# A change to a kernel

A Trainium2 kernel in Tile. Each change is traced through the code before it is run; then its result is given, and at the end why.

## The inputs

From the reference program:

~~~python
kernel_name = 'mk_macaron_d1_jaxref_r8_b4f904'
~~~

The reference program's inputs, by name, type and shape:

~~~text
L0_attn_u: float32 [8, 512, 128]
L0_attn_WA: float32 [128, 128]
L0_attn_WB: float32 [128, 128]
L0_attn_WAf: float32 [128, 128]
L0_attn_WBf: float32 [128, 128]
L0_attn_w1: float32 [1, 128]
L0_attn_w2: float32 [1, 128]
L0_attn_b: float32 [1]
L0_attn_Wc: float32 [1, 128]
L0_ffn_centroids: float32 [64, 128]
L0_ffn_expert_biases: float32 [64]
L0_ffn_Ws_up: float32 [128, 64]
L0_ffn_Ws_down: float32 [64, 128]
L0_ffn_W_up: float32 [64, 128, 64]
L0_ffn_W_down: float32 [64, 64, 128]
~~~

## The kernel

This version passes the check below.

~~~python
from contextlib import ExitStack
import concourse.bass as bass
import concourse.tile as tile
from concourse import mybir
from concourse.masks import make_identity
from concourse._compat import with_exitstack
F32 = mybir.dt.float32
AF = mybir.ActivationFunctionType
ALU = mybir.AluOpType
AX = mybir.AxisListType
P = 128
EPS_LN = 1e-5
EPS_W = 1e-8
LOWEST = -3.4028234663852886e38
GROUP = 4
SCALE_LAG = 16
DOWN_LAG = 19
CW_BUFS = 4
@with_exitstack
def macaron_kernel(
    ctx: ExitStack,
    tc: tile.TileContext,
    x: bass.AP,
    wb: bass.AP,
    wbf: bass.AP,
    w1: bass.AP,
    w2: bass.AP,
    b: bass.AP,
    centroids: bass.AP,
    expert_biases: bass.AP,
    ws_up: bass.AP,
    ws_down: bass.AP,
    w_up: bass.AP,
    w_down: bass.AP,
    out: bass.AP,
):
    nc = tc.nc
    B, T, D = x.shape
    E, _, F = w_up.shape
    NT = T // P
    NP = E // 2
    NG = NP // GROUP
    D1 = D + 1
    assert D == P and 2 * F == P and NP % GROUP == 0
    const = ctx.enter_context(tc.tile_pool(name="const", bufs=1))
    resid = ctx.enter_context(tc.tile_pool(name="resid", bufs=1))
    norm = ctx.enter_context(tc.tile_pool(name="norm", bufs=2))
    route = ctx.enter_context(tc.tile_pool(name="route", bufs=2))
    small = ctx.enter_context(tc.tile_pool(name="small", bufs=4))
    cwp = ctx.enter_context(tc.tile_pool(name="cwp", bufs=CW_BUFS))
    hid = ctx.enter_context(tc.tile_pool(name="hid", bufs=DOWN_LAG + 3))
    dram = ctx.enter_context(tc.tile_pool(name="dram", bufs=2, space=bass.MemoryType.DRAM))
    ps_up = ctx.enter_context(tc.tile_pool(name="ps_up", bufs=4, space=bass.MemoryType.PSUM))
    ps_y = ctx.enter_context(tc.tile_pool(name="ps_y", bufs=2, space=bass.MemoryType.PSUM))
    ps_m = ctx.enter_context(tc.tile_pool(name="ps_m", bufs=2, space=bass.MemoryType.PSUM))
    ctx.enter_context(tc.manual_schedule())
    xs = [
        resid.tile([P, NT, D], F32, tag=f"x{s}", name=f"x{s}") for s in range(B)
    ]
    ident = const.tile([P, P], F32, name="ident")
    make_identity(nc, ident)
    minus_half = const.tile([P, NT], F32, name="minus_half")
    nc.gpsimd.memset(minus_half, -0.5)
    first = const.tile([P, P], F32, name="first")
    last = const.tile([P, P], F32, name="last")
    nc.gpsimd.memset(first, 0.0)
    nc.gpsimd.memset(last, 0.0)
    nc.gpsimd.tensor_copy(first[:, 0:1], ident[:, 0:1])
    nc.gpsimd.tensor_copy(last[:, P - 1 : P], ident[:, P - 1 : P])
    warm = const.tile([P, 1], F32, name="warm")
    nc.scalar.activation(warm, ident[:, 0:1], AF.Silu)
    def load_x(s):
        nc.sync.dma_start(out=xs[s], in_=x[s].rearrange("(n p) d -> p n d", p=P))
    wup = const.tile([P, E, F], F32, name="wup")
    wdn = const.tile([P, NP, D], F32, name="wdn")
    wsup = const.tile([P, F], F32, name="wsup")
    wsdn = const.tile([F, D], F32, name="wsdn")
    cent = const.tile([E, D], F32, name="cent")
    bias_bc = const.tile([P, E], F32, name="bias_bc")
    wb_sb = const.tile([D, D], F32, name="wb_sb")
    wbf_sb = const.tile([D, D], F32, name="wbf_sb")
    w12 = const.tile([P, 2, D], F32, name="w12")
    w12c = const.tile([D, 2], F32, name="w12c")
    b_bc = const.tile([P, 1], F32, name="b_bc")
    def load_up(e0, e1):
        nc.sync.dma_start(
            out=wup[:, e0:e1, :], in_=w_up[e0:e1].rearrange("e d f -> d e f")
        )
    def load_down(e0, e1):
        nc.sync.dma_start(
            out=wdn[:, e0 // 2 : e1 // 2, :],
            in_=w_down[e0:e1].rearrange("(q two) f d -> (two f) q d", two=2),
        )
    load_x(0)
    nc.sync.dma_start(out=cent, in_=centroids)
    nc.sync.dma_start(out=wsup, in_=ws_up)
    load_up(0, E // 8)
    nc.sync.dma_start(out=bias_bc, in_=expert_biases.partition_broadcast(P))
    load_up(E // 8, E // 4)
    load_up(E // 4, E // 2)
    load_up(E // 2, E)
    nc.sync.dma_start(out=wsdn, in_=ws_down)
    load_down(0, E // 4)
    load_x(1)
    for e0 in range(E // 4, E, E // 4):
        load_down(e0, e0 + E // 4)
    for s in range(2, B):
        load_x(s)
    nc.sync.dma_start(out=wb_sb, in_=wb)
    nc.sync.dma_start(out=wbf_sb, in_=wbf)
    nc.sync.dma_start(out=w12[:, 0, :], in_=w1[0].partition_broadcast(P))
    nc.sync.dma_start(out=w12[:, 1, :], in_=w2[0].partition_broadcast(P))
    with nc.allow_non_contiguous_dma(reason="two columns, once"):
        nc.sync.dma_start(out=w12c[:, 0:1], in_=w1.rearrange("o d -> d o"))
        nc.sync.dma_start(out=w12c[:, 1:2], in_=w2.rearrange("o d -> d o"))
    nc.sync.dma_start(out=b_bc, in_=b.partition_broadcast(P))
    def transposed(dst, src, rows):
        ps = ps_m.tile([P, 512], F32, tag="m", name="turn_ps")
        nc.tensor.transpose(ps[:, :rows], src, ident[:rows, :rows])
        nc.scalar.copy(dst, ps[:, :rows])
    cent_t = const.tile([P, E], F32, name="cent_t")
    transposed(cent_t, cent, E)
    mix_b = const.tile([P, D1], F32, name="mix_b")
    mix_bf = const.tile([P, D1], F32, name="mix_bf")
    half_b = const.tile([P, 1], F32, name="half_b")
    def make_mix():
        for k, (dst, src) in enumerate(((mix_b, wb_sb), (mix_bf, wbf_sb))):
            transposed(dst[:, :D], src, D)
            ps = ps_m.tile([P, 512], F32, tag="m", name="gate_ps")
            nc.tensor.matmul(
                ps[:, 0:1], lhsT=src, rhs=w12c[:, k : k + 1], start=True, stop=True
            )
            nc.scalar.copy(dst[:, D:D1], ps[:, 0:1])
            yield
        nc.scalar.mul(half_b, b_bc, 0.5)
    def stats(src, name):
        st = small.tile([P, NT, nc.vector.BN_STATS_DIM], F32, tag="st", name=f"st_{name}")
        mv = small.tile([P, NT, nc.vector.BN_AGGR_DIM], F32, tag="mv", name=f"mv_{name}")
        for j in range(NT):
            nc.vector.bn_stats(st[:, j, :], src[:, j, :])
        for j in range(NT):
            nc.vector.bn_aggr(mv[:, j, :], st[:, j, :])
        rstd = small.tile([P, NT], F32, tag="rstd", name=f"rstd_{name}")
        nc.gpsimd.tensor_scalar(rstd, mv[:, :, 1], EPS_LN, None, ALU.add)
        nc.gpsimd.tensor_tensor(rstd, rstd, minus_half, ALU.pow)
        return mv, rstd
    def normed(src, mv, rstd, width, name):
        u = norm.tile([P, NT, width], F32, tag=f"u{width}", name=f"u_{name}")
        for j in range(NT):
            nc.vector.tensor_scalar(
                u[:, j, :D],
                src[:, j, :],
                mv[:, j, 0:1],
                rstd[:, j : j + 1],
                ALU.subtract,
                ALU.mult,
            )
        return u
    def turned(src, name):
        ps = ps_m.tile([P, 512], F32, tag="m", name=f"ps_{name}")
        for j in range(NT):
            nc.tensor.transpose(ps[:, j * P : (j + 1) * P], src[:, j, :D], ident)
        return ps
    def mix(s):
        xt = xs[s]
        mv, rstd = stats(xt, f"mix{s}")
        yield
        u = normed(xt, mv, rstd, D1, f"mix{s}")
        for k, j in ((0, 0), (1, NT - 1)):
            ew = norm.tile([P, D], F32, tag="ew", name=f"ew{s}_{k}")
            nc.vector.tensor_tensor(ew, u[:, j, :D], w12[:, k, :], ALU.mult)
            nc.vector.tensor_reduce(u[:, j, D:D1], ew, AX.X, ALU.add)
        yield
        yield
        ps = turned(u, f"mixt{s}")
        ut = norm.tile([P, T + 1], F32, tag="mixt", name=f"mixt{s}")
        nc.gpsimd.memset(ut[:, 0:1], 0.0)
        nc.gpsimd.memset(ut[:, T : T + 1], 0.0)
        nc.scalar.copy(ut[:, 1:T], ps[:, 1:T])
        yield
        yield
        gam = small.tile([P, NT], F32, tag="gam", name=f"gam{s}")
        halves = []
        for half in range(NT // 2):
            pfb = ps_m.tile([P, 2, D1], F32, tag="m", name=f"pfb{s}_{half}")
            halves.append(pfb)
            for k in range(2):
                j = 2 * half + k
                edge = j == 0
                if edge:
                    nc.tensor.matmul(
                        pfb[:, k, :], lhsT=first, rhs=u[:, j, :], start=True, stop=False
                    )
                nc.tensor.matmul(
                    pfb[:, k, :],
                    lhsT=ut[:, j * P : (j + 1) * P],
                    rhs=mix_b,
                    start=not edge,
                    stop=False,
                )
                edge = j == NT - 1
                nc.tensor.matmul(
                    pfb[:, k, :],
                    lhsT=ut[:, j * P + 1 : (j + 1) * P + 1],
                    rhs=mix_bf,
                    start=False,
                    stop=not edge,
                )
                if edge:
                    nc.tensor.matmul(
                        pfb[:, k, :], lhsT=last, rhs=u[:, j, :], start=False, stop=True
                    )
            nc.scalar.activation(
                gam[:, 2 * half : 2 * half + 2],
                pfb[:, :, D],
                AF.Tanh,
                bias=half_b,
                scale=0.5,
            )
            yield
        sg = small.tile([P, NT], F32, tag="sg", name=f"sg{s}")
        nc.vector.tensor_scalar(sg, gam, 0.5, 0.5, ALU.mult, ALU.add)
        rest = small.tile([P, NT], F32, tag="rest", name=f"rest{s}")
        nc.vector.tensor_scalar(rest, gam, -0.5, 0.5, ALU.mult, ALU.add)
        for j in range(NT):
            nc.vector.scalar_tensor_tensor(
                xt[:, j, :],
                halves[j // 2][:, j % 2, :D],
                sg[:, j : j + 1],
                xt[:, j, :],
                ALU.mult,
                ALU.add,
            )
        yield
        for j in range(NT):
            nc.vector.scalar_tensor_tensor(
                xt[:, j, :], u[:, j, :D], rest[:, j : j + 1], xt[:, j, :], ALU.mult, ALU.add
            )
        yield
    items = [(layer, s) for layer in range(2) for s in range(B)]
    uts = {}
    cw_ts = {}
    cw_tiles = {}
    def load_cw(g):
        i, q = divmod(g, NG)
        t = cwp.tile([P, GROUP, T], F32, tag="cw", name=f"cw{g}")
        rows = cw_ts[i][2 * GROUP * q : 2 * GROUP * (q + 1), :].rearrange(
            "(g two) t -> two g t", two=2
        )
        for e in range(2):
            nc.sync.dma_start(
                out=t[e * F : (e + 1) * F, :, :], in_=rows[e].partition_broadcast(F)
            )
        cw_tiles[g] = t
    def prep(i):
        layer, s = items[i]
        if layer == 1:
            yield from mix(s)
        mv, rstd = stats(xs[s], f"f{i}")
        yield
        u = normed(xs[s], mv, rstd, D, f"f{i}")
        yield
        yield
        ps = turned(u, f"ft{i}")
        ut = norm.tile([P, T], F32, tag="ut", name=f"ut{i}")
        nc.scalar.copy(ut, ps)
        uts[i] = ut
        yield
        pa = ps_m.tile([P, NT, E], F32, tag="m", name=f"pa{i}")
        for j in range(NT):
            nc.tensor.matmul(
                pa[:, j, :], lhsT=ut[:, j * P : (j + 1) * P], rhs=cent_t, start=True, stop=True
            )
        yield
        biased = route.tile([P, NT, E], F32, tag="biased", name=f"biased{i}")
        nc.vector.tensor_tensor(
            biased, pa, bias_bc.unsqueeze(1).to_broadcast([P, NT, E]), ALU.add
        )
        sig = route.tile([P, NT, E], F32, tag="rsig", name=f"rsig{i}")
        nc.scalar.activation(sig, pa, AF.Sigmoid)
        top = route.tile([P, NT, 8], F32, tag="top", name=f"top{i}")
        left = route.tile([P, NT, E], F32, tag="left", name=f"left{i}")
        for j in range(NT):
            nc.vector.max(top[:, j, :], biased[:, j, :])
        yield
        for j in range(NT):
            nc.vector.match_replace(left[:, j, :], top[:, j, :], biased[:, j, :], LOWEST)
        yield
        cw = route.tile([P, NT, E], F32, tag="cw", name=f"cwtok{i}")
        nc.vector.tensor_tensor(left, left, biased, ALU.not_equal)
        nc.vector.tensor_tensor(cw, sig, left, ALU.mult)
        yield
        tot = small.tile([P, NT], F32, tag="tot", name=f"tot{i}")
        nc.vector.tensor_reduce(tot, cw, AX.X, ALU.add)
        nc.vector.tensor_scalar(tot, tot, EPS_W, None, ALU.add)
        inv = small.tile([P, NT], F32, tag="inv", name=f"inv{i}")
        nc.vector.reciprocal(inv, tot)
        nc.vector.tensor_tensor(
            cw, cw, inv.unsqueeze(2).to_broadcast([P, NT, E]), ALU.mult
        )
        yield
        yield
        pc = ps_m.tile([P, 512], F32, tag="m", name=f"pc{i}")
        for j in range(NT):
            nc.tensor.transpose(pc[:E, j * P : (j + 1) * P], cw[:, j, :], ident)
        cw_sb = route.tile([E, T], F32, tag="cw_sb", name=f"cw_sb{i}")
        nc.scalar.copy(cw_sb, pc[:E, :])
        cw_t = dram.tile([E, T], F32, tag="cw_t", name=f"cw_t{i}")
        nc.sync.dma_start(out=cw_t, in_=cw_sb)
        cw_ts[i] = cw_t
    def finish(i, yt):
        layer, s = items[i]
        po = ps_m.tile([P, NT, D], F32, tag="m", name=f"po{i}")
        for j in range(NT):
            nc.tensor.transpose(po[:, j, :], yt[:, j * P : (j + 1) * P], ident)
        nc.vector.tensor_tensor(xs[s], po, xs[s], ALU.add)
        if layer == 1:
            nc.sync.dma_start(out=out[s].rearrange("(n p) d -> p n d", p=P), in_=xs[s])
    NB = NP + 1
    hs = {}
    ys = {}
    later = {}
    def up(n):
        i, blk = divmod(n, NB)
        rows = F if blk == 0 else P
        ph = ps_up.tile([P, T], F32, tag="ph", name=f"ph{n}")
        if blk == 0:
            w = wsup
        else:
            pair = blk - 1
            w = wup[:, 2 * pair : 2 * pair + 2, :].rearrange("d e f -> d (e f)")
        nc.tensor.matmul(ph[:rows, :], lhsT=w, rhs=uts[i], start=True, stop=True)
        h = hid.tile([P, T], F32, tag="h", name=f"h{n}")
        nc.scalar.activation(h[:rows, :], ph[:rows, :], AF.Silu)
        hs[n] = h
    def scale(n):
        i, blk = divmod(n, NB)
        if blk == 0:
            return
        q, g = divmod(blk - 1, GROUP)
        group = i * NG + q
        h = hs[n]
        nc.vector.tensor_tensor(h, h, cw_tiles[group][:, g, :], ALU.mult)
        if g == GROUP - 1:
            cw_tiles.pop(group)
            if group + CW_BUFS < len(items) * NG:
                load_cw(group + CW_BUFS)
    def down(n):
        i, blk = divmod(n, NB)
        if blk == 0:
            ys[i] = ps_y.tile([P, T], F32, tag="y", name=f"y{i}")
            w, h = wsdn, hs.pop(n)[:F, :]
        else:
            w, h = wdn[:, blk - 1, :], hs.pop(n)
        nc.tensor.matmul(ys[i], lhsT=w, rhs=h, start=blk == 0, stop=blk == NB - 1)
        if blk == NB - 1:
            yt = norm.tile([P, T], F32, tag="yt", name=f"yt{i}")
            nc.scalar.mul(yt, ys.pop(i), 0.5)
            later[n + 2] = lambda: finish(i, yt)
    total = len(items) * NB
    coming = prep(0)
    while 0 not in uts:
        next(coming)
    mixing = make_mix()
    for n in range(total + DOWN_LAG):
        i, blk = divmod(n, NB)
        if n < total:
            if blk == 0 and i > 0:
                for _ in coming or ():
                    pass
            if i > 0 and blk == 1 or i == 0 and blk == SCALE_LAG - 2:
                for _ in coming or ():
                    pass
                if i == 0:
                    for g in range(CW_BUFS):
                        load_cw(g)
                coming = prep(i + 1) if i + 1 < len(items) else None
            up(n)
        if 0 <= n - SCALE_LAG < total:
            scale(n - SCALE_LAG)
        if n >= DOWN_LAG:
            down(n - DOWN_LAG)
        if n - DOWN_LAG in later:
            later.pop(n - DOWN_LAG)()
        if coming is not None and n < total:
            next(coming, None)
        if i == 1 and n < total:
            next(mixing, None)
    for k in sorted(later):
        later[k]()
_INS = [
    "L0_attn_u",
    "L0_attn_WB",
    "L0_attn_WBf",
    "L0_attn_w1",
    "L0_attn_w2",
    "L0_attn_b",
    "L0_ffn_centroids",
    "L0_ffn_expert_biases",
    "L0_ffn_Ws_up",
    "L0_ffn_Ws_down",
    "L0_ffn_W_up",
    "L0_ffn_W_down",
]
_OUTS = [((8, 512, 128), "float32")]
def kernel(**inputs):
    import numpy as _np
    import concourse.bacc as _bacc
    import concourse.tile as _tile
    from concourse import mybir as _mybir
    from concourse.bass_utils import run_bass_kernel_spmd as _run
    nc = _bacc.Bacc("TRN2", target_bir_lowering=False, num_devices=1)
    arrays, args = {}, []
    for name in _INS:
        a = _np.ascontiguousarray(inputs[name])
        arrays[f"in_{name}_dram"] = a
        args.append(nc.dram_tensor(f"in_{name}_dram", a.shape, _mybir.dt.from_np(a.dtype), kind="ExternalInput").ap())
    for i, (shape, dtype) in enumerate(_OUTS):
        dt = _mybir.dt.from_np(_np.dtype(dtype))
        args.append(nc.dram_tensor(f"out_{i}_dram", shape, dt, kind="ExternalOutput").ap())
    with _tile.TileContext(nc) as tc:
        macaron_kernel(tc, *args)
    r = _run(nc, [arrays], core_ids=[0])
    return r.results[0]["out_0_dram"]
~~~

## The check

Each version is built for the chip and then run in the instruction-level simulator with its race detector on. The run must end, and the outputs must be finite and agree with the reference within bounds. A version can fail by a data race, a semaphore race, a deadlock, NaN or inf, wrong values, a read of memory that it has not written, or a refusal by the build. The simulator fills memory that was never written with NaN and refuses most reads of bytes that still belong to an earlier tile. Tile gives a tile its slot at its first write; tiles of one tag take their slots in the order in which the code first writes them, while other ready work may be reordered; a deadlock over slots is found when the kernel is built.

## Change 1, to the kernel above

~~~diff
--- before.py
+++ after.py
@@ -13,9 +13,10 @@
 EPS_W = 1e-8
 LOWEST = -3.4028234663852886e38
 GROUP = 4
-SCALE_LAG = 16
-DOWN_LAG = 19
+SCALE_LAG = 22
+DOWN_LAG = 25
 CW_BUFS = 4
+FIRST = 14
 @with_exitstack
 def macaron_kernel(
     ctx: ExitStack,
@@ -40,8 +41,9 @@
     NT = T // P
     NP = E // 2
     NG = NP // GROUP
-    D1 = D + 1
-    assert D == P and 2 * F == P and NP % GROUP == 0
+    H = T // 2
+    NH = NT // 2
+    assert D == P and 2 * F == P and E == F and NT == 4 and NP % GROUP == 0
     const = ctx.enter_context(tc.tile_pool(name="const", bufs=1))
     resid = ctx.enter_context(tc.tile_pool(name="resid", bufs=1))
     norm = ctx.enter_context(tc.tile_pool(name="norm", bufs=2))
@@ -61,20 +63,14 @@
     make_identity(nc, ident)
     minus_half = const.tile([P, NT], F32, name="minus_half")
     nc.gpsimd.memset(minus_half, -0.5)
-    first = const.tile([P, P], F32, name="first")
-    last = const.tile([P, P], F32, name="last")
-    nc.gpsimd.memset(first, 0.0)
-    nc.gpsimd.memset(last, 0.0)
-    nc.gpsimd.tensor_copy(first[:, 0:1], ident[:, 0:1])
-    nc.gpsimd.tensor_copy(last[:, P - 1 : P], ident[:, P - 1 : P])
     warm = const.tile([P, 1], F32, name="warm")
     nc.scalar.activation(warm, ident[:, 0:1], AF.Silu)
     def load_x(s):
         nc.sync.dma_start(out=xs[s], in_=x[s].rearrange("(n p) d -> p n d", p=P))
     wup = const.tile([P, E, F], F32, name="wup")
     wdn = const.tile([P, NP, D], F32, name="wdn")
-    wsup = const.tile([P, F], F32, name="wsup")
-    wsdn = const.tile([F, D], F32, name="wsdn")
+    wsl = const.tile([P, 2, 2, F], F32, name="wsl")
+    wsdn = const.tile([P, D], F32, name="wsdn")
     cent = const.tile([E, D], F32, name="cent")
     bias_bc = const.tile([P, E], F32, name="bias_bc")
     wb_sb = const.tile([D, D], F32, name="wb_sb")
@@ -93,46 +89,54 @@
         )
     load_x(0)
     nc.sync.dma_start(out=cent, in_=centroids)
-    nc.sync.dma_start(out=wsup, in_=ws_up)
+    for k in range(2):
+        nc.sync.dma_start(out=wsl[:, k, k, :], in_=ws_up)
     load_up(0, E // 8)
     nc.sync.dma_start(out=bias_bc, in_=expert_biases.partition_broadcast(P))
     load_up(E // 8, E // 4)
     load_up(E // 4, E // 2)
     load_up(E // 2, E)
-    nc.sync.dma_start(out=wsdn, in_=ws_down)
+    load_x(1)
     load_down(0, E // 4)
-    load_x(1)
-    for e0 in range(E // 4, E, E // 4):
-        load_down(e0, e0 + E // 4)
-    for s in range(2, B):
-        load_x(s)
-    nc.sync.dma_start(out=wb_sb, in_=wb)
-    nc.sync.dma_start(out=wbf_sb, in_=wbf)
-    nc.sync.dma_start(out=w12[:, 0, :], in_=w1[0].partition_broadcast(P))
-    nc.sync.dma_start(out=w12[:, 1, :], in_=w2[0].partition_broadcast(P))
-    with nc.allow_non_contiguous_dma(reason="two columns, once"):
-        nc.sync.dma_start(out=w12c[:, 0:1], in_=w1.rearrange("o d -> d o"))
-        nc.sync.dma_start(out=w12c[:, 1:2], in_=w2.rearrange("o d -> d o"))
-    nc.sync.dma_start(out=b_bc, in_=b.partition_broadcast(P))
+    load_down(E // 4, E // 2)
+    def load_rest():
+        for k in range(2):
+            nc.sync.dma_start(out=wsdn[k * F : (k + 1) * F, :], in_=ws_down)
+        load_down(E // 2, E)
+        for s in range(2, B):
+            load_x(s)
+        nc.sync.dma_start(out=wb_sb, in_=wb)
+        nc.sync.dma_start(out=wbf_sb, in_=wbf)
+        nc.sync.dma_start(out=w12[:, 0, :], in_=w1[0].partition_broadcast(P))
+        nc.sync.dma_start(out=w12[:, 1, :], in_=w2[0].partition_broadcast(P))
+        with nc.allow_non_contiguous_dma(reason="two columns, once"):
+            nc.sync.dma_start(out=w12c[:, 0:1], in_=w1.rearrange("o d -> d o"))
+            nc.sync.dma_start(out=w12c[:, 1:2], in_=w2.rearrange("o d -> d o"))
+        nc.sync.dma_start(out=b_bc, in_=b.partition_broadcast(P))
     def transposed(dst, src, rows):
         ps = ps_m.tile([P, 512], F32, tag="m", name="turn_ps")
         nc.tensor.transpose(ps[:, :rows], src, ident[:rows, :rows])
         nc.scalar.copy(dst, ps[:, :rows])
-    cent_t = const.tile([P, E], F32, name="cent_t")
-    transposed(cent_t, cent, E)
-    mix_b = const.tile([P, D1], F32, name="mix_b")
-    mix_bf = const.tile([P, D1], F32, name="mix_bf")
+    turn_ps = ps_m.tile([P, 512], F32, tag="m", name="cent_ps")
+    nc.tensor.transpose(turn_ps[:, :E], cent, ident[:E, :E])
+    for k in range(2):
+        nc.scalar.copy(wsl[:, k, 1 - k, :], turn_ps[:, :E])
+    mix_b = const.tile([P, D], F32, name="mix_b")
+    mix_bf = const.tile([P, D], F32, name="mix_bf")
+    gate = const.tile([P, 2, D], F32, name="gate")
     half_b = const.tile([P, 1], F32, name="half_b")
     def make_mix():
+        nc.scalar.mul(half_b, b_bc, 0.5)
         for k, (dst, src) in enumerate(((mix_b, wb_sb), (mix_bf, wbf_sb))):
-            transposed(dst[:, :D], src, D)
-            ps = ps_m.tile([P, 512], F32, tag="m", name="gate_ps")
-            nc.tensor.matmul(
-                ps[:, 0:1], lhsT=src, rhs=w12c[:, k : k + 1], start=True, stop=True
-            )
-            nc.scalar.copy(dst[:, D:D1], ps[:, 0:1])
+            transposed(dst, src, D)
+            w_rep = norm.tile([D, P], F32, tag="w_rep", name=f"w_rep{k}")
+            nc.vector.tensor_copy(w_rep, w12c[:, k : k + 1].to_broadcast([D, P]))
             yield
-        nc.scalar.mul(half_b, b_bc, 0.5)
+            yield
+            ps = ps_m.tile([P, 512], F32, tag="m", name=f"gate_ps{k}")
+            nc.tensor.matmul(ps[:, :D], lhsT=w_rep, rhs=src, start=True, stop=True)
+            nc.scalar.copy(gate[:, k, :], ps[:, :D])
+            yield
     def stats(src, name):
         st = small.tile([P, NT, nc.vector.BN_STATS_DIM], F32, tag="st", name=f"st_{name}")
         mv = small.tile([P, NT, nc.vector.BN_AGGR_DIM], F32, tag="mv", name=f"mv_{name}")
@@ -144,11 +148,11 @@
         nc.gpsimd.tensor_scalar(rstd, mv[:, :, 1], EPS_LN, None, ALU.add)
         nc.gpsimd.tensor_tensor(rstd, rstd, minus_half, ALU.pow)
         return mv, rstd
-    def normed(src, mv, rstd, width, name):
-        u = norm.tile([P, NT, width], F32, tag=f"u{width}", name=f"u_{name}")
+    def normed(src, mv, rstd, name):
+        u = norm.tile([P, NT, D], F32, tag="u", name=f"u_{name}")
         for j in range(NT):
             nc.vector.tensor_scalar(
-                u[:, j, :D],
+                u[:, j, :],
                 src[:, j, :],
                 mv[:, j, 0:1],
                 rstd[:, j : j + 1],
@@ -159,86 +163,85 @@
     def turned(src, name):
         ps = ps_m.tile([P, 512], F32, tag="m", name=f"ps_{name}")
         for j in range(NT):
-            nc.tensor.transpose(ps[:, j * P : (j + 1) * P], src[:, j, :D], ident)
+            nc.tensor.transpose(ps[:, j * P : (j + 1) * P], src[:, j, :], ident)
         return ps
+    def dot(acc, u, w, name):
+        junk = norm.tile([P, D], F32, tag="junk", name=f"junk_{name}")
+        nc.vector.tensor_tensor_reduce(
+            out=junk,
+            in0=u,
+            in1=w,
+            scale=1.0,
+            scalar=0.0,
+            op0=ALU.mult,
+            op1=ALU.add,
+            accum_out=acc,
+        )
     def mix(s):
         xt = xs[s]
         mv, rstd = stats(xt, f"mix{s}")
         yield
-        u = normed(xt, mv, rstd, D1, f"mix{s}")
-        for k, j in ((0, 0), (1, NT - 1)):
-            ew = norm.tile([P, D], F32, tag="ew", name=f"ew{s}_{k}")
-            nc.vector.tensor_tensor(ew, u[:, j, :D], w12[:, k, :], ALU.mult)
-            nc.vector.tensor_reduce(u[:, j, D:D1], ew, AX.X, ALU.add)
-        yield
+        u = normed(xt, mv, rstd, f"mix{s}")
+        yield
+        own = small.tile([P, NT], F32, tag="own", name=f"own{s}")
+        nxt = small.tile([P, NT + 1], F32, tag="nxt", name=f"nxt{s}")
+        for j in range(NT):
+            dot(nxt[:, j : j + 1], u[:, j, :], gate[:, 1, :], f"n{s}_{j}")
+        dot(nxt[:, NT : NT + 1], u[:, NT - 1, :], w12[:, 1, :], f"nl{s}")
+        succ = dram.tile([P + 1, NT], F32, tag="succ", name=f"succ{s}")
+        with nc.allow_non_contiguous_dma(reason="a word for each token"):
+            nc.sync.dma_start(out=succ[:P, :], in_=nxt[:, :NT])
+            nc.sync.dma_start(out=succ[P : P + 1, : NT - 1], in_=nxt[0:1, 1:NT])
+            nc.sync.dma_start(out=succ[P : P + 1, NT - 1 : NT], in_=nxt[P - 1 : P, NT : NT + 1])
         yield
         ps = turned(u, f"mixt{s}")
+        for j in range(NT):
+            dot(own[:, j : j + 1], u[:, j, :], gate[:, 0, :], f"o{s}_{j}")
+        first = small.tile([P, 1], F32, tag="first", name=f"first{s}")
+        dot(first, u[:, 0, :], w12[:, 0, :], f"of{s}")
+        nc.vector.tensor_copy(own[0:1, 0:1], first[0:1, :])
         ut = norm.tile([P, T + 1], F32, tag="mixt", name=f"mixt{s}")
         nc.gpsimd.memset(ut[:, 0:1], 0.0)
         nc.gpsimd.memset(ut[:, T : T + 1], 0.0)
         nc.scalar.copy(ut[:, 1:T], ps[:, 1:T])
+        ends = small.tile([P, 2], F32, tag="ends", name=f"ends{s}")
+        nc.scalar.copy(ends, ps[:, 0 : T : T - 1])
+        yield
+        got = small.tile([P, NT], F32, tag="got", name=f"got{s}")
+        nc.sync.dma_start(out=got, in_=succ[1 : P + 1, :])
+        yield
+        pf = ps_m.tile([P, T], F32, tag="m", name=f"pf{s}")
+        nc.tensor.matmul(pf, lhsT=mix_b, rhs=ut[:, 0:T], start=True, stop=False)
+        nc.tensor.matmul(pf, lhsT=mix_bf, rhs=ut[:, 1 : T + 1], start=False, stop=True)
+        f = norm.tile([P, T], F32, tag="f", name=f"f{s}")
+        nc.scalar.copy(f, pf)
+        nc.vector.tensor_tensor(f[:, 0 : T : T - 1], f[:, 0 : T : T - 1], ends, ALU.add)
         yield
         yield
         gam = small.tile([P, NT], F32, tag="gam", name=f"gam{s}")
-        halves = []
-        for half in range(NT // 2):
-            pfb = ps_m.tile([P, 2, D1], F32, tag="m", name=f"pfb{s}_{half}")
-            halves.append(pfb)
-            for k in range(2):
-                j = 2 * half + k
-                edge = j == 0
-                if edge:
-                    nc.tensor.matmul(
-                        pfb[:, k, :], lhsT=first, rhs=u[:, j, :], start=True, stop=False
-                    )
-                nc.tensor.matmul(
-                    pfb[:, k, :],
-                    lhsT=ut[:, j * P : (j + 1) * P],
-                    rhs=mix_b,
-                    start=not edge,
-                    stop=False,
-                )
-                edge = j == NT - 1
-                nc.tensor.matmul(
-                    pfb[:, k, :],
-                    lhsT=ut[:, j * P + 1 : (j + 1) * P + 1],
-                    rhs=mix_bf,
-                    start=False,
-                    stop=not edge,
-                )
-                if edge:
-                    nc.tensor.matmul(
-                        pfb[:, k, :], lhsT=last, rhs=u[:, j, :], start=False, stop=True
-                    )
-            nc.scalar.activation(
-                gam[:, 2 * half : 2 * half + 2],
-                pfb[:, :, D],
-                AF.Tanh,
-                bias=half_b,
-                scale=0.5,
-            )
-            yield
+        nc.vector.tensor_tensor(gam, own, got, ALU.add)
+        nc.scalar.activation(gam, gam, AF.Tanh, bias=half_b, scale=0.5)
+        pb = ps_m.tile([P, NT, D], F32, tag="m", name=f"pb{s}")
+        for j in range(NT):
+            nc.tensor.transpose(pb[:, j, :], f[:, j * P : (j + 1) * P], ident)
+        yield
         sg = small.tile([P, NT], F32, tag="sg", name=f"sg{s}")
         nc.vector.tensor_scalar(sg, gam, 0.5, 0.5, ALU.mult, ALU.add)
         rest = small.tile([P, NT], F32, tag="rest", name=f"rest{s}")
         nc.vector.tensor_scalar(rest, gam, -0.5, 0.5, ALU.mult, ALU.add)
         for j in range(NT):
             nc.vector.scalar_tensor_tensor(
-                xt[:, j, :],
-                halves[j // 2][:, j % 2, :D],
-                sg[:, j : j + 1],
-                xt[:, j, :],
-                ALU.mult,
-                ALU.add,
+                xt[:, j, :], pb[:, j, :], sg[:, j : j + 1], xt[:, j, :], ALU.mult, ALU.add
             )
         yield
         for j in range(NT):
             nc.vector.scalar_tensor_tensor(
-                xt[:, j, :], u[:, j, :D], rest[:, j : j + 1], xt[:, j, :], ALU.mult, ALU.add
+                xt[:, j, :], u[:, j, :], rest[:, j : j + 1], xt[:, j, :], ALU.mult, ALU.add
             )
         yield
     items = [(layer, s) for layer in range(2) for s in range(B)]
     uts = {}
+    shared = {}
     cw_ts = {}
     cw_tiles = {}
     def load_cw(g):
@@ -258,7 +261,7 @@
             yield from mix(s)
         mv, rstd = stats(xs[s], f"f{i}")
         yield
-        u = normed(xs[s], mv, rstd, D, f"f{i}")
+        u = normed(xs[s], mv, rstd, f"f{i}")
         yield
         yield
         ps = turned(u, f"ft{i}")
@@ -266,10 +269,28 @@
         nc.scalar.copy(ut, ps)
         uts[i] = ut
         yield
+        sl = ps_m.tile([P, 2, H], F32, tag="m", name=f"sl{i}")
+        hsh = route.tile([P, H], F32, tag="hsh", name=f"hsh{i}")
+        lg = route.tile([P, H], F32, tag="lg", name=f"lg{i}")
+        for k in range(2):
+            nc.tensor.matmul(
+                sl[:, k, :],
+                lhsT=wsl[:, k, :, :].rearrange("d a f -> d (a f)"),
+                rhs=ut[:, k * H : (k + 1) * H],
+                start=True,
+                stop=True,
+            )
+            at, other = slice(k * F, (k + 1) * F), slice((1 - k) * F, (2 - k) * F)
+            nc.vector.tensor_copy(lg[other, :], sl[other, k, :])
+            nc.scalar.activation(hsh[at, :], sl[at, k, :], AF.Silu)
+        shared[i] = hsh
+        yield
         pa = ps_m.tile([P, NT, E], F32, tag="m", name=f"pa{i}")
-        for j in range(NT):
-            nc.tensor.matmul(
-                pa[:, j, :], lhsT=ut[:, j * P : (j + 1) * P], rhs=cent_t, start=True, stop=True
+        for j in range(NH):
+            nc.tensor.transpose(
+                pa[:, 2 * j : 2 * j + 2, :].rearrange("p c e -> p (c e)"),
+                lg[:, j * P : (j + 1) * P],
+                ident,
             )
         yield
         biased = route.tile([P, NT, E], F32, tag="biased", name=f"biased{i}")
@@ -300,13 +321,18 @@
         )
         yield
         yield
-        pc = ps_m.tile([P, 512], F32, tag="m", name=f"pc{i}")
-        for j in range(NT):
-            nc.tensor.transpose(pc[:E, j * P : (j + 1) * P], cw[:, j, :], ident)
-        cw_sb = route.tile([E, T], F32, tag="cw_sb", name=f"cw_sb{i}")
-        nc.scalar.copy(cw_sb, pc[:E, :])
+        pc = ps_m.tile([P, H], F32, tag="m", name=f"pc{i}")
+        for j in range(NH):
+            nc.tensor.transpose(
+                pc[:, j * P : (j + 1) * P],
+                cw[:, 2 * j : 2 * j + 2, :].rearrange("p c e -> p (c e)"),
+                ident,
+            )
+        cw_sb = route.tile([P, H], F32, tag="cw_sb", name=f"cw_sb{i}")
+        nc.scalar.copy(cw_sb, pc)
         cw_t = dram.tile([E, T], F32, tag="cw_t", name=f"cw_t{i}")
-        nc.sync.dma_start(out=cw_t, in_=cw_sb)
+        nc.sync.dma_start(out=cw_t[:, H:], in_=cw_sb[:E, :])
+        nc.sync.dma_start(out=cw_t[:, :H], in_=cw_sb[E:, :])
         cw_ts[i] = cw_t
     def finish(i, yt):
         layer, s = items[i]
@@ -316,29 +342,19 @@
         nc.vector.tensor_tensor(xs[s], po, xs[s], ALU.add)
         if layer == 1:
             nc.sync.dma_start(out=out[s].rearrange("(n p) d -> p n d", p=P), in_=xs[s])
-    NB = NP + 1
     hs = {}
     ys = {}
     later = {}
     def up(n):
-        i, blk = divmod(n, NB)
-        rows = F if blk == 0 else P
+        i, pair = divmod(n, NP)
         ph = ps_up.tile([P, T], F32, tag="ph", name=f"ph{n}")
-        if blk == 0:
-            w = wsup
-        else:
-            pair = blk - 1
-            w = wup[:, 2 * pair : 2 * pair + 2, :].rearrange("d e f -> d (e f)")
-        nc.tensor.matmul(ph[:rows, :], lhsT=w, rhs=uts[i], start=True, stop=True)
+        w = wup[:, 2 * pair : 2 * pair + 2, :].rearrange("d e f -> d (e f)")
+        nc.tensor.matmul(ph, lhsT=w, rhs=uts[i], start=True, stop=True)
         h = hid.tile([P, T], F32, tag="h", name=f"h{n}")
-        nc.scalar.activation(h[:rows, :], ph[:rows, :], AF.Silu)
+        nc.scalar.activation(h, ph, AF.Silu)
         hs[n] = h
     def scale(n):
-        i, blk = divmod(n, NB)
-        if blk == 0:
-            return
-        q, g = divmod(blk - 1, GROUP)
-        group = i * NG + q
+        group, g = divmod(n, GROUP)
         h = hs[n]
         nc.vector.tensor_tensor(h, h, cw_tiles[group][:, g, :], ALU.mult)
         if g == GROUP - 1:
@@ -346,34 +362,48 @@
             if group + CW_BUFS < len(items) * NG:
                 load_cw(group + CW_BUFS)
     def down(n):
-        i, blk = divmod(n, NB)
-        if blk == 0:
+        i, pair = divmod(n, NP)
+        if pair == 0:
             ys[i] = ps_y.tile([P, T], F32, tag="y", name=f"y{i}")
-            w, h = wsdn, hs.pop(n)[:F, :]
-        else:
-            w, h = wdn[:, blk - 1, :], hs.pop(n)
-        nc.tensor.matmul(ys[i], lhsT=w, rhs=h, start=blk == 0, stop=blk == NB - 1)
-        if blk == NB - 1:
+        nc.tensor.matmul(
+            ys[i],
+            lhsT=wdn[:, pair, :],
+            rhs=hs.pop(n),
+            start=pair == 0,
+            stop=pair == NP - 1,
+        )
+        if pair in (1, 2):
+            k = pair - 1
+            at = slice(k * F, (k + 1) * F)
+            nc.tensor.matmul(
+                ys[i][:, k * H : (k + 1) * H],
+                lhsT=wsdn[at, :],
+                rhs=shared[i][at, :],
+                start=False,
+                stop=False,
+            )
+        if pair == NP - 1:
             yt = norm.tile([P, T], F32, tag="yt", name=f"yt{i}")
             nc.scalar.mul(yt, ys.pop(i), 0.5)
             later[n + 2] = lambda: finish(i, yt)
-    total = len(items) * NB
+    total = len(items) * NP
     coming = prep(0)
-    while 0 not in uts:
+    while 0 not in shared:
         next(coming)
     mixing = make_mix()
     for n in range(total + DOWN_LAG):
-        i, blk = divmod(n, NB)
+        i, pair = divmod(n, NP)
         if n < total:
-            if blk == 0 and i > 0:
+            if pair == 0 and i > 0:
                 for _ in coming or ():
                     pass
-            if i > 0 and blk == 1 or i == 0 and blk == SCALE_LAG - 2:
+            if i > 0 and pair == 1 or i == 0 and pair == FIRST:
                 for _ in coming or ():
                     pass
                 if i == 0:
                     for g in range(CW_BUFS):
                         load_cw(g)
+                    load_rest()
                 coming = prep(i + 1) if i + 1 < len(items) else None
             up(n)
         if 0 <= n - SCALE_LAG < total:
@@ -384,7 +414,7 @@
             later.pop(n - DOWN_LAG)()
         if coming is not None and n < total:
             next(coming, None)
-        if i == 1 and n < total:
+        if i == 2 and n < total:
             next(mixing, None)
     for k in sorted(later):
         later[k]()
~~~

### Trace

**Step 1. The hunks, in order.**
- Constants: `SCALE_LAG` 22, `DOWN_LAG` 25 (`hid` gets 28 bufs), new `FIRST = 14`.
- `H = 256`, `NH = 2`; the assert gives E = F = 64, NT = 4, NP = 32, NG = 8.
- `first` and `last` constants removed.
- `wsup` becomes `wsl` [P,2,2,F]; `wsdn` becomes [P,D].
- Loads: `ws_up` into `wsl[:, k, k, :]`; the late loads move into `load_rest`; transposed centroids go into `wsl[:, k, 1-k, :]`; `make_mix` builds `gate` from `w_rep`.
- `normed` loses `width`; tag `u` is shared by `mix` and `prep`.
- New `dot` (`tensor_tensor_reduce`); `mix` rewritten with `own`, `nxt`, DRAM `succ`, `got`, `ends`, `pf`, `f`, `pb`.
- `prep`: `normed` call; new `sl`, `hsh`, `lg`; `pa` filled by transposes of `lg`.
- `pc` [P,H] filled from column pairs of `cw`; two DMAs into halves of `cw_t`.
- `up` indexes by NP, `scale` by GROUP.
- `down` adds the shared expert at pairs 1 and 2; driver uses `FIRST` and calls `load_rest`.
- `mixing` advances at `i == 2`.

**Step 2. `sl`: do ScalarE and VectorE collide?** `sl` is 2×256×4 = 2048 bytes, one bank. The tile is written by `nc.tensor.matmul`, read by `nc.vector.tensor_copy(lg[other, :], ...)` and by `nc.scalar.activation(hsh[at, :], ...)`. The Trainium skill, "PSUM — Partial Sum Buffer", says any two engines in one bank and quadrant collide. For one k, `at` and `other` are disjoint quadrant pairs. Across k, VectorE reads partitions 64–127 at k=0 and ScalarE reads them at k=1, with the k=1 matmul between. All are accesses to one tile in one bank by different engines, which Tile serializes. The second `start=True` clears bits, not data, and each matmul is its own group.

**Step 3. Contents of `lg` and `hsh`.**
- k=0: `wsl[:,0]` = [ws_up | cent_t]. Rows 0–63 are the shared hidden for tokens 0–255, rows 64–127 the logits for tokens 0–255.
- k=1: `wsl[:,1]` = [cent_t | ws_up]. Rows 0–63 are logits for tokens 256–511, rows 64–127 the shared hidden.
- So `lg[:64]` holds tokens 256–511 and `lg[64:]` tokens 0–255; `hsh[:64]` holds tokens 0–255 and `hsh[64:]` tokens 256–511.
All four quarters of `wsl` are written before the first `prep`.

**Step 4. Token order through the routing.** The transpose of `lg[:, j*128:(j+1)*128]` puts token 256+128j+p in `pa[p, 2j]` and token 128j+p in `pa[p, 2j+1]`. The routing works per (partition, slot), so the permutation is harmless inside it. The transpose back gives `pc[c*64+e, j*128+p] = cw[p, 2j+c, e]`. Rows 0–63, column t, are token 256+t, and `cw_t[:, H:]` takes `cw_sb[:E, :]`. Rows 64–127 are token t, and `cw_t[:, :H]` takes them. The permutation is undone.

**Step 5. Shared expert in `ys`.** Pair 0 has `start=True` over all 512 columns and 128 partitions, setting every bit. At pair 1, `wsdn[0:64]` with `hsh[0:64]` adds into columns 0–255; at pair 2, `wsdn[64:128]` with `hsh[64:128]` adds into 256–511. Both operands start on the same partition, and the token halves match step 3. The same page warns that TensorE writes from different row tiles into one bank collide. The row-0 matmul (K=64) and the row-64 matmul are separated by the full K=128 matmul of pair 2. The Trainium skill, "TensorE: Matmul & The Clock Gate", says matmuls start and end in program order and that a weight load overlaps in-flight matmuls only when row groups differ. The full-array matmul between them shares rows with both, so the two half tiles are not in flight together. How the race detector treats a K=64 write beside a K=128 write is not printed.

**Step 6. Lifetimes.**
- `hsh` (2 bufs): item i is read at n = 32i+26 and 32i+27. `hsh{i+2}` is written in `prep(i+2)`, which starts at 32(i+1)+1, later.
- `ut` (2 bufs): `ut{i+2}` is written after 32(i+1)+1, when all `up` of item i are emitted.
- `h`: written at n, last read at n+25; 26 live against 28.
- `ys`: `y{i}` is freed at 32i+56, `y{i+2}` is written at 32i+89.
- `u`: the `mix` tile is last read in the `rest` loop, before `prep` writes its own.
- `w_rep` k=0,1 fit two bufs; `junk` has no reader.

**Step 7. `cw_ts` lookups.** Group g is loaded at `scale(4(g-4)+3)`, loop n = 4g−13+22 = 4g+9. For g = 8i that is n = 32i+9. `prep(i)` is drained at n = 32i, so `cw_ts[i]` exists. For item 0, `load_cw(0..3)` runs at n=14, before `scale(0)` at n=22. `cw_t{i+2}` is written by 32(i+2); the last read of `cw_t{i}` is g = 8i+7, n = 32i+37. `prep(i+2)` begins at 32i+33 and reaches that DMA at least twelve yields later, after n = 32i+37.

**Step 8. `load_rest` at n=14.** First readers: `wsdn` at n=26, `wdn` pair 16 at n=41, `xs[2]` at n=33, `wb_sb`, `w12c`, `b_bc` at n=64. `make_mix` has six yields and completes within n=64..70; `mix(0)` starts in `prep(8)` at n=225. `finish(i)` for layer 0 runs at 32i+58, long before `mix(i)` at 32(i+7)+1. Every read follows its write.

**Step 9. PSUM tag `m`, two slots.** Lifetimes across yields: `ps` in `mix` is read in its own segment; `pf` likewise; `sl` likewise; `pa` and `pb` live one or two yields. `po` and the `make_mix` tiles are written and read within one call. At most one generator tile is held while another is taken, so two slots suffice.

**Step 10. `mix` arithmetic.**
- `w_rep[a,p] = w_k[a]`, so `gate[p,k,:] = Σ_a w_k[a]·W[a,:]`, the old column `src.T @ w12c` laid along the free axis.
- The old logit for token t was u[t]·g0 + u[t+1]·g1, with w1 at t=0 in place of g0 and u[T−1]·w2 at the last token.
- `own` matches, with `own[0,0]` replaced from `first`.
- `got[p,j] = succ[p+1,j]`. For p<127 this is the next token's dot. Row 128 holds `nxt[0, j+1]` for j<3 and `nxt[127, 4]` for j=3. All 129×4 words are written before `got`, ordered as accesses to a DRAM pool tile.
- `pf[d,t] = mix_b.T ut[:,t] + mix_bf.T ut[:,t+1]`, with columns 0 and 512 zero. `ps[:, 0:512:511]` picks columns 0 and 511, adding u[0] and u[511] as `first` and `last` did.
- `pb` restores token-major layout; each `scalar_tensor_tensor` has one PSUM input.

**Step 11. Space, per partition.** `const` about 71 KiB, `resid` 16, `norm` about 22, `route` about 19, `cwp` 32, `hid` 56, `small` about 2: about 218 KiB by that rough count, so each is recomputed. `const`: `wup` 16384, `wdn` 16384, `wsl` 1024, `w12` 1024, `gate` 1024, seven tiles of 512 (`ident`, `wsdn`, `cent`, `wb_sb`, `wbf_sb`, `mix_b`, `mix_bf`) 3584, `bias_bc` 256, small ones about 200: 39 KiB, not 71. `route`: five 1 KiB tags plus `hsh`, `lg`, `cw_sb` less overlap gives biased, rsig, left, cw, cw_sb, hsh, lg = 7 KiB plus `top`, doubled, 14.3 KiB. `norm`: u, mixt, f, ut, yt at 2 KiB, `junk` and `w_rep` at 0.5, doubled, 22 KiB. Total about 181 KiB against about 208. PSUM stays 4+2+2 banks.

**Step 12. Forecast.** No certain fault appears. The riskiest new accesses are the half-array matmuls into `ys[i]`, kept apart by the pair-2 full matmul. The definition of `tensor_tensor_reduce` is not printed; if its accumulator output is refused or seeded otherwise, the build or the values would fail. On the printed lines the version should pass.

Verdict before the run: it passes the check (chance of passing: 62 in 100).

### Result

The version failed with a data race.

~~~text
PsumBankConflict: PSUM bank conflict (core 0): PE WRITE(y0_404) and the earlier PE WRITE(y0_404) both use PSUM bank 4, partitions 0-31, and nothing orders them: the earlier instruction is PE instruction #51 and engine PE is only synchronized with PE instructions through #43. PSUM collision: two Tensor Engine matmuls from different row tiles (stationary operands at SBUF partitions 0 and 64, tiling mode 64x128) write the same PSUM bank quadrant (partitions 0-127 and 0-127) without ordering. The PE array runs different row tiles of one tiling mode concurrently; on trn2 this is NRT error 1004 (PSUM_COLLISION) at 4 or more fp32 columns per matmul and silently wrong sums at 1-2 columns.
Prior Instruction I-420 :  PE Matmult wait:S[DMAHW6_49]>=48 out=[dt.float32@y0_404_set:[[512, 128], [1, 256]]] in=[dt.float32@hsh0_163_set:[[256, 64], [1, 256]], dt.float32@wsdn_109_set:[[128, 64], [1, 128]]] start_tensor_calc=False stop_tensor_calc=False tile_size=(64, 128) tile_position=(0, 0)  update:S[PE_49]++1
Current Instruction I-427 :  PE Matmult wait:S[DMAHW7_49]>=48 out=[dt.float32@y0_404_set+256:[[512, 128], [1, 256]]] in=[dt.float32@hsh0_163_set+16384:[[256, 64], [1, 256]], dt.float32@wsdn_109_set+8192:[[128, 64], [1, 128]]] start_tensor_calc=False stop_tensor_calc=False tile_size=(64, 128) tile_position=(64, 0)  update:S[PE_49]++1
~~~

## Trying a fix

Bank 4 holds `y0`. Instruction I-420 is the pair-1 matmul, `wsdn[0:64]` with `hsh0[0:64]`, tile position (0, 0); I-427 is the pair-2 one at (64, 0), writing from element 256. Both cover partitions 0-127. Step 5 took the pair-2 K=128 matmul between them for a separator, but it writes without a semaphore wait on I-420: PE is synchronized only through #43, and I-420 is #51. Disjoint columns do not help within a bank and quadrant. The lines `lhsT=wsdn[at, :]` and `rhs=shared[i][at, :]` set it off. A repair has to remove the row tiles. Zeroed weight halves allow K=128 without clearing `hsh` for every item; separate PSUM tiles would need a bank, and all eight are taken. No other matmul starts at partition 64.

~~~diff
--- before.py
+++ after.py
@@ -71,5 +71,6 @@
     wdn = const.tile([P, NP, D], F32, name="wdn")
     wsl = const.tile([P, 2, 2, F], F32, name="wsl")
-    wsdn = const.tile([P, D], F32, name="wsdn")
+    wsdn = const.tile([P, 2, D], F32, name="wsdn")
+    nc.gpsimd.memset(wsdn, 0.0)
     cent = const.tile([E, D], F32, name="cent")
     bias_bc = const.tile([P, E], F32, name="bias_bc")
@@ -102,5 +103,5 @@
     def load_rest():
         for k in range(2):
-            nc.sync.dma_start(out=wsdn[k * F : (k + 1) * F, :], in_=ws_down)
+            nc.sync.dma_start(out=wsdn[k * F : (k + 1) * F, k, :], in_=ws_down)
         load_down(E // 2, E)
         for s in range(2, B):
@@ -375,9 +376,8 @@
         if pair in (1, 2):
             k = pair - 1
-            at = slice(k * F, (k + 1) * F)
             nc.tensor.matmul(
                 ys[i][:, k * H : (k + 1) * H],
-                lhsT=wsdn[at, :],
-                rhs=shared[i][at, :],
+                lhsT=wsdn[:, k, :],
+                rhs=shared[i],
                 start=False,
                 stop=False,
~~~

Both shared matmuls now use all 128 rows, so no row tiles remain in `ys[i]`. The unwanted half of `hsh` is finite, fully written and multiplied by zero, so the sums are unchanged. `wsdn` grows by 512 bytes per partition, which the total of about 181 KiB allows. The memset precedes both loads and Tile orders them. The remaining risk is a fault that the first one hid, mostly in `mix`: the `succ` transfers or the `tensor_tensor_reduce` accumulator. Chance of passing: 82 in 100.

The patched version passed the check.

The pass confirms that full-height matmuls remove the reported conflict; the patched version was not run on a chip. The patch cures the fault and adds no wait between the shared matmuls. The sentence "A repair has to remove the row tiles" is too strong: a semaphore chain by which PE waits for the first shared matmul before the second would also order them. It gives up the K=64 row tiles, 512 bytes per partition and a memset, and keeps the halved `hsh` layout. The forecast risk in `mix` did not show. No other printed matmul needs mending.

## Why change 1 failed

The Trainium skill, "PSUM — Partial Sum Buffer", leaves it to software to synchronize different row tiles that write one bank. Tile adds only queue order between two TensorE accesses to a bank of one tile. Before the change, `wsdn` was read once per item, at `blk == 0`, from partition 0, and every other matmul into `ys[i]` had K=128, so no bank held two row tiles.

Chip harm is not settled (not run): error 1004 needs the two matmuls to overlap.

The trace in hindsight. Step 5 reached the right pair and closed it wrongly: "The full-array matmul between them shares rows with both, so the two half tiles are not in flight together." The statements it cites concern matmul start and end order and weight-load overlap; the step drew from them an order that no wait in the program gives. The PSUM page cited in the same step asks for software synchronization, and the step never looked for a wait.

The printed code showed there was none. Between n=26 and n=27 PE waits on older work: `ph` slots four steps back and `h` tiles last written by `scale` three steps back. Step 12 repeated the assumption with "kept apart by the pair-2 full matmul".

Step 7 also miscounts: layer-0 `prep` has eleven yields before the `cw_t` DMA, not "at least twelve". Its conclusion stands. In step 10, "each `scalar_tensor_tensor` has one PSUM input" holds only for the loop that reads `pb`; the loop with `rest` has none, so the limit of one is still kept.

To carry over. When a change adds matmuls in one tiling mode whose operands start at different SBUF partitions (K below 128) and write the same PSUM bank and 32-partition quadrant, find a semaphore chain by which PE waits for the first before the second, put an explicit PE drain between them, give each row tile its own bank, or pad with zeros to K=128 so that no two row tiles share the bank and quadrant. Program order, or a full matmul in between, is not such a chain.
